# Reordering of the per-slot schedule of the scan phase on the tensor, scalar, GpSimd and vector engines, with new waits for the shared PSUM buffers xb and zb

A Trainium2 kernel in raw Bass, reviewed for correctness before it was run.

## The reference

~~~python
import numpy as np
import jax
import jax.numpy as jnp
def _softmax(x, axis=-1):
    return jax.nn.softmax(x, axis=axis)
def _gelu(x):
    return jax.nn.gelu(x, approximate=True)
def _silu(x):
    return jax.nn.silu(x)
def _sigmoid(x):
    return jax.nn.sigmoid(x)
def _layernorm(x, axis=-1, eps=1e-05):
    m = jnp.mean(x, axis=axis, keepdims=True)
    v = jnp.var(x, axis=axis, keepdims=True)
    return (x - m) / jnp.sqrt(v + eps)
def _scatter_add(tgt, idx, src, axis=0):
    return tgt.at[idx].add(src)
def _segment_sum(src, seg, n):
    return jax.ops.segment_sum(src, seg, n)
kernel_name = 'mk_prb_d1_jaxref_r8_455eb1'
def setup_inputs(seed: int=0):
    np.random.seed(seed)
    _w = jnp.asarray
    def _L0_attn_setup():
        import jax, jax.numpy as jnp
        import numpy as np
        HID = 512
        NH = 128
        HD = 64
        DIN = NH * HD
        G = 8
        N = 128
        K = 4
        CS = 32
        EPS = 1e-05
        GROUP_SIZE = DIN // G
        CONV_DIM = DIN + 2 * G * N
        PROJ = DIN + CONV_DIM + NH
        def segment_sum(x):
            k = x.shape[-1]
            xe = jnp.broadcast_to(x[..., None], x.shape + (k,))
            xe = jnp.where(jnp.tril(jnp.ones((k, k), bool), -1), xe, 0.0)
            s = jnp.cumsum(xe, axis=-2)
            return jnp.where(jnp.tril(jnp.ones((k, k), bool), 0), s, -jnp.inf)
        key = jax.random.key(seed)
        ks = jax.random.split(key, 9)
        std = 0.02
        return {'hidden_states': jax.random.normal(ks[0], (2, 256, HID), jnp.float32), 'in_proj_w': jax.random.normal(ks[1], (PROJ, HID), jnp.float32) * std, 'conv_w': jax.random.normal(ks[2], (CONV_DIM, 1, K), jnp.float32) * 0.1, 'conv_b': jax.random.normal(ks[3], (CONV_DIM,), jnp.float32) * 0.01, 'dt_bias': jax.random.uniform(ks[4], (NH,), jnp.float32, -4.0, -2.0), 'A_log': jnp.log(jax.random.uniform(ks[5], (NH,), jnp.float32, 1.0, 16.0)), 'D': jnp.ones((NH,), jnp.float32), 'norm_w': jnp.ones((DIN,), jnp.float32), 'out_proj_w': jax.random.normal(ks[8], (HID, DIN), jnp.float32) * std}
    _L0_attn_in = _L0_attn_setup()
    def _L0_ffn_setup():
        import jax, jax.numpy as jnp
        import numpy as np
        DIM = 512
        INTER = 1792
        SPARSITY = 32
        RANK = 16
        key = jax.random.key(seed)
        ks = jax.random.split(key, 5)
        B, T = (32, 1)
        x = jax.random.normal(ks[0], (B, T, DIM), dtype=jnp.float32)
        c1_w = jax.random.normal(ks[1], (RANK, DIM), dtype=jnp.float32) * (1.0 / np.sqrt(DIM))
        c2_w = jax.random.normal(ks[2], (INTER, RANK), dtype=jnp.float32) * (1.0 / np.sqrt(RANK))
        w1 = jax.random.normal(ks[3], (INTER, DIM), dtype=jnp.float32) * (1.0 / np.sqrt(DIM))
        w2t = jax.random.normal(ks[4], (INTER, DIM), dtype=jnp.float32) * (1.0 / np.sqrt(INTER))
        return {'x': x, 'c1_w': c1_w, 'c2_w': c2_w, 'w1': w1, 'w2t': w2t}
    _L0_ffn_in = _L0_ffn_setup()
    _d = {'L0_attn_hidden_states': _L0_attn_in['hidden_states'], 'L0_attn_in_proj_w': _L0_attn_in['in_proj_w'], 'L0_attn_conv_w': _L0_attn_in['conv_w'], 'L0_attn_conv_b': _L0_attn_in['conv_b'], 'L0_attn_dt_bias': _L0_attn_in['dt_bias'], 'L0_attn_A_log': _L0_attn_in['A_log'], 'L0_attn_D': _L0_attn_in['D'], 'L0_attn_norm_w': _L0_attn_in['norm_w'], 'L0_attn_out_proj_w': _L0_attn_in['out_proj_w'], 'L0_ffn_c1_w': _L0_ffn_in['c1_w'], 'L0_ffn_c2_w': _L0_ffn_in['c2_w'], 'L0_ffn_w1': _L0_ffn_in['w1'], 'L0_ffn_w2t': _L0_ffn_in['w2t']}
    _x0 = _d['L0_attn_hidden_states']
    _d['L0_attn_hidden_states'] = jax.random.normal(jax.random.fold_in(jax.random.key(seed), 1), (1, 1024, 512), dtype=_x0.dtype)
    del _x0
    return _d
def reference(L0_attn_hidden_states, L0_attn_in_proj_w, L0_attn_conv_w, L0_attn_conv_b, L0_attn_dt_bias, L0_attn_A_log, L0_attn_D, L0_attn_norm_w, L0_attn_out_proj_w, L0_ffn_c1_w, L0_ffn_c2_w, L0_ffn_w1, L0_ffn_w2t):
    def _L0_attn_ref(hidden_states, in_proj_w, conv_w, conv_b, dt_bias, A_log, D, norm_w, out_proj_w):
        import jax, jax.numpy as jnp
        import numpy as np
        HID = 512
        NH = 128
        HD = 64
        DIN = NH * HD
        G = 8
        N = 128
        K = 4
        CS = 32
        EPS = 1e-05
        GROUP_SIZE = DIN // G
        CONV_DIM = DIN + 2 * G * N
        PROJ = DIN + CONV_DIM + NH
        def segment_sum(x):
            k = x.shape[-1]
            xe = jnp.broadcast_to(x[..., None], x.shape + (k,))
            xe = jnp.where(jnp.tril(jnp.ones((k, k), bool), -1), xe, 0.0)
            s = jnp.cumsum(xe, axis=-2)
            return jnp.where(jnp.tril(jnp.ones((k, k), bool), 0), s, -jnp.inf)
        b, l, _ = hidden_states.shape
        zxbcdt = hidden_states @ in_proj_w.T
        gate = zxbcdt[..., :DIN]
        xBC = zxbcdt[..., DIN:DIN + CONV_DIM]
        dt = zxbcdt[..., DIN + CONV_DIM:]
        conv = jax.lax.conv_general_dilated(jnp.transpose(xBC, (0, 2, 1)), conv_w, (1,), [(K - 1, 0)], feature_group_count=CONV_DIM, dimension_numbers=('NCH', 'OIH', 'NCH'))
        xBC = jax.nn.silu(jnp.transpose(conv + conv_b[None, :, None], (0, 2, 1)))
        x = xBC[..., :DIN].reshape(b, l, NH, HD)
        B = xBC[..., DIN:DIN + G * N].reshape(b, l, G, N)
        C = xBC[..., DIN + G * N:].reshape(b, l, G, N)
        B = jnp.repeat(B, NH // G, axis=2)
        C = jnp.repeat(C, NH // G, axis=2)
        A = -jnp.exp(A_log)
        dt = jax.nn.softplus(dt + dt_bias)
        pad = (CS - l % CS) % CS
        def padl(t):
            return jnp.pad(t, [(0, 0), (0, pad)] + [(0, 0)] * (t.ndim - 2))
        D_res = D[None, None, :, None] * padl(x)
        xs = x * dt[..., None]
        Adt = A[None, None, :] * dt
        nc = (l + pad) // CS
        def chunk(t):
            return padl(t).reshape((b, nc, CS) + t.shape[2:])
        xs, B, C = (chunk(xs), chunk(B), chunk(C))
        Ac = jnp.transpose(chunk(Adt), (0, 3, 1, 2))
        A_cumsum = jnp.cumsum(Ac, axis=-1)
        L = jnp.exp(segment_sum(Ac))
        Gm = jnp.einsum('bcihn,bcjhn->bhcij', C, B)
        Y_diag = jnp.einsum('bhcij,bcjhd->bcihd', Gm * L, xs)
        decay_states = jnp.exp(A_cumsum[..., -1:] - A_cumsum)
        states = jnp.einsum('bckhn,bhck,bckhd->bchdn', B, decay_states, xs)
        A_tail = jnp.pad(A_cumsum[..., -1], ((0, 0), (0, 0), (1, 0)))
        decay_chunk = jnp.exp(segment_sum(A_tail))
        states = jnp.concatenate([jnp.zeros_like(states[:, :1]), states], axis=1)
        new_states = jnp.einsum('bhzc,bchdn->bzhdn', decay_chunk, states)
        states = new_states[:, :-1]
        state_decay = jnp.exp(A_cumsum)
        Y_off = jnp.einsum('bckhn,bchdn,bhck->bckhd', C, states, state_decay)
        y = (Y_diag + Y_off).reshape(b, l + pad, NH, HD) + D_res
        y = y[:, :l].reshape(b, l, DIN)
        y = y * jax.nn.silu(gate)
        yg = y.reshape(b, l, G, GROUP_SIZE)
        var = jnp.mean(yg * yg, axis=-1, keepdims=True)
        y = (yg * jax.lax.rsqrt(var + EPS)).reshape(b, l, DIN) * norm_w
        return y @ out_proj_w.T
    def _L0_ffn_ref(x, c1_w, c2_w, w1, w2t):
        import jax, jax.numpy as jnp
        import numpy as np
        DIM = 512
        INTER = 1792
        SPARSITY = 32
        RANK = 16
        B, T, M = x.shape
        xf = x.reshape(B * T, M)
        inter = xf @ c1_w.T @ c2_w.T
        n_blocks = INTER // SPARSITY
        blk = inter.reshape(B * T, n_blocks, SPARSITY)
        idx = jnp.argmax(blk, axis=-1) + jnp.arange(0, INTER, SPARSITY)
        w1_g = w1[idx]
        w2_g = w2t[idx]
        h = jax.nn.relu(jnp.einsum('bkm,bm->bk', w1_g, xf))
        out = jnp.einsum('bk,bkm->bm', h, w2_g)
        return out.reshape(B, T, M)
    x = L0_attn_hidden_states
    xn = _layernorm(x, axis=-1)
    x = x + _L0_attn_ref(xn, L0_attn_in_proj_w, L0_attn_conv_w, L0_attn_conv_b, L0_attn_dt_bias, L0_attn_A_log, L0_attn_D, L0_attn_norm_w, L0_attn_out_proj_w) + _L0_ffn_ref(xn, L0_ffn_c1_w, L0_ffn_c2_w, L0_ffn_w1, L0_ffn_w2t)
    return x
_drawn_inputs = setup_inputs
def setup_inputs(seed=0):
    import zlib
    import numpy as np
    out = dict(_drawn_inputs(seed))
    spreads = {'L0_attn_D': (1.0, 0.2), 'L0_attn_norm_w': (1.0, 0.2)}
    factors = {}
    for name, (base, spread) in spreads.items():
        noise = np.random.default_rng([zlib.crc32(name.encode()), seed]).standard_normal(out[name].shape)
        drawn = base * np.exp(spread * noise) if base else spread * noise
        out[name] = jnp.asarray(drawn.astype(out[name].dtype))
    for name, factor in factors.items():
        out[name] = (out[name] * factor).astype(out[name].dtype)
    return out
~~~

## The kernel before

This version passed the check below.

Parts that the change does not touch are left out, as marked.

~~~python
from contextlib import ExitStack
import concourse.bass as bass
from concourse import mybir
F32 = mybir.dt.float32
BF16 = mybir.dt.bfloat16
ALU = mybir.AluOpType
ACT = mybir.ActivationFunctionType
AX = mybir.AxisListType
P = 128
L = 1024
HID = 512
KT = HID // P
NH = 128
HD = 64
DIN = NH * HD
G = 8
N = 128
CW = 4
HG = NH // G
GC = HG * HD
XT = GC // P
WT = XT + 2
HALVES = 2
TH = L // HALVES
CH = TH // P
NT = L // P
EPS = 1e-5
INTER = 1792
BLK = 32
NB = INTER // BLK
RANK = 16
FT = INTER // P
FN = INTER // 4
TABS = 4
CREDIT = 4
TILES = [([0, 1], [2]), ([3], []), ([4], []), ([5], []), ([6], [7]), ([8], [9])]
SLOTS = CH + 2
def bc(ap, axis, shape):
    return ap.unsqueeze(axis).broadcast_to(shape)
def build(nc, hidden, wz, wx, wdt, cw, cb, dt_bias, a_log, d_skip, norm_w, wout, c1, c2, w1, w2, out):
    sets = ExitStack()
    with sets:
        def sb(ctx, name, shape, dt=F32):
            return ctx.enter_context(nc.sbuf_tensor(name, shape, dt))
        def pb(ctx, name, shape, dt=F32):
            return ctx.enter_context(nc.psum_tensor(name, shape, dt))
        def sem(name):
            return sets.enter_context(nc.semaphore(name))
        cs_dram = nc.dram_tensor("cs_scratch", [NT, NH, P], F32, kind="Internal").ap()
        tab_dram = nc.dram_tensor("tab_scratch", [HALVES, G, P, TABS * CH * HG], F32, kind="Internal").ap()
        cst_dram = nc.dram_tensor("csj_scratch", [HALVES, G, P, CH * HG], F32, kind="Internal").ap()
        state_dram = nc.dram_tensor("state_scratch", [G, P, GC], F32, kind="Internal").ap()
        rest_dram = nc.dram_tensor("rest_scratch", [P, CH * HID], F32, kind="Internal").ap()
        halo_dram = nc.dram_tensor("halo_scratch", [G, P, WT * (CW - 1)], F32, kind="Internal").ap()
# ... lines 55 to 64 left out
def prologue(nc, sb, sem, banks, acc, xnT, ident, upper, epsc, hidden, wdt, dt_bias, a_log, c1, c2, w1, w2,
             cs_dram, tab_dram, cst_dram, rest_dram):
    TT = G * HG
    with ExitStack() as ctx:
# ... lines 69 to 128 left out
        def _(sp):
            for t in range(NT):
                sp.dma_start(residual(t), hidden[t * P:(t + 1) * P, :]).then_inc(s_hid[t], 16)
            sp.dma_start(wdts[:], wdt).then_inc(s_w["dt"], 16)
            sp.dma_start(dtb[:], bc(dt_bias, 0, [P, NH])).then_inc(s_w["dt"], 16)
            sp.dma_start(aneg[:], bc(a_log, 0, [P, NH])).then_inc(s_w["dt"], 16)
            sp.dma_start(c1s[:], c1).then_inc(s_w["c"], 16)
            sp.dma_start(c2s[:], c2).then_inc(s_w["c"], 16)
# ... lines 137 to 151 left out
        def _(pool):
            pool.memset(ident[:], 0.0).then_inc(s_pool, 1)
            pool.memset(upper[:], 1.0).then_inc(s_pool, 1)
            pool.memset(epsc[:], EPS).then_inc(s_const, 1)
# ... lines 156 to 163 left out
        def _(act):
# ... lines 165 to 167 left out
            for t in range(NT):
                act.wait_ge(s_xt, t + 1)
                act.activation(xnT[:, :, t * P:(t + 1) * P],
                               banks[t % 2][:, 0:HID].rearrange("p (k c) -> p k c", k=KT),
                               ACT.Copy).then_inc(s_xnT, 1)
            act.wait_ge(s_w["dt"], 48)
            act.activation(aneg[:], aneg[:], ACT.Exp).then_inc(s_dact, 1)
# ... lines 175 to 178 left out
            for half in range(2):
                act.wait_ge(s_r, half + 1)
                act.activation(tT[:, half * 512:(half + 1) * 512], banks[3][0:RANK, half * 512:(half + 1) * 512],
                               ACT.Copy).then_inc(s_rc, 1)
            for half in range(HALVES):
                act.wait_ge(s_csm, NT + half + 1)
                act.activation(csT[:, half * CH:(half + 1) * CH, :],
                               banks[1][:, half * 512:(half + 1) * 512].rearrange("p (t c) -> p t c", t=CH),
                               ACT.Copy).then_inc(s_csT, 1)
            for half in range(HALVES):
                c0, c1_ = half * CH, (half + 1) * CH
# ... lines 190 to 196 left out
            for t in range(NT):
                for b in range(2):
# ... lines 199 to 201 left out
                    act.activation(hmT[:, 7 * b:7 * b + 7, :],
                                   banks[b][:, 0:7 * P].rearrange("p (f c) -> p f c", f=7),
                                   ACT.Copy).then_inc(s_htc, 1)
        @block.vector
        def _(dve):
# ... lines 207 to 214 left out
            for t in range(NT):
                if t >= 2:
                    dve.wait_ge(s_xt, t - 1)
                dve.tensor_scalar(xn[:, t % 2, :], residual(t), mv[:, t, 0:1], rstd[:, t:t + 1],
                                  ALU.subtract, ALU.mult).then_inc(s_xn, 1)
            dve.wait_ge(s_w["dt"], 48)
            for half in range(2):
                dve.wait_ge(s_dtm, half + 1)
                dve.tensor_tensor(v[:, half * CH:(half + 1) * CH, :],
                                  high[:, half * 512:(half + 1) * 512].rearrange("p (t h) -> p t h", t=CH),
                                  bc(dtb[:], 1, [P, CH, NH]), ALU.add).then_inc(s_v, 1)
            dve.wait_ge(s_v, 2)
            dve.scalar_tensor_tensor(out=av[:], in0=v[:], scalar=-1.0, in1=v[:], op0=ALU.mult,
                                     op1=ALU.min).then_inc(s_sp, 1)
            dve.wait_ge(s_dact, 2)
            dve.tensor_scalar(tot[:], av[:], 1.0, None, ALU.add).then_inc(s_v, 1)
            dve.wait_ge(s_v, 3)
            dve.tensor_scalar(cs[:], tot[:], 1.0, None, ALU.subtract).then_inc(s_sp, 1)
            dve.wait_ge(s_sp, 2)
            dve.tensor_scalar(dt[:], cs[:], 0.0, None, ALU.is_equal).then_inc(s_v, 1)
            dve.wait_ge(s_v, 4)
            dve.tensor_tensor(cs[:], cs[:], dt[:], ALU.add).then_inc(s_v, 1)
            dve.wait_ge(s_v, 5)
            dve.reciprocal(cs[:], cs[:]).then_inc(s_v, 1)
            dve.wait_ge(s_dact, 3)
            dve.tensor_tensor(tot[:], tot[:], dt[:], ALU.add).then_inc(s_v, 1)
            dve.wait_ge(s_v, 7)
            dve.tensor_tensor(tot[:], tot[:], av[:], ALU.mult).then_inc(s_v, 1)
            dve.wait_ge(s_v, 8)
            dve.tensor_tensor(tot[:], tot[:], cs[:], ALU.mult).then_inc(s_v, 1)
            dve.wait_ge(s_v, 9)
            dve.scalar_tensor_tensor(out=dt[:], in0=v[:], scalar=0.0, in1=tot[:], op0=ALU.max,
                                     op1=ALU.add).then_inc(s_v, 1)
            dve.wait_ge(s_v, 10)
            dve.scalar_tensor_tensor(out=v[:], in0=dt[:], scalar=-1.0, in1=bc(aneg[:], 1, [P, NT, NH]),
                                     op0=ALU.mult, op1=ALU.mult).then_inc(s_sp, 1)
            for t in range(NT):
                dve.wait_ge(s_csm, t + 1)
# ... lines 253 to 270 left out
            for t in range(NT):
# ... lines 272 to 286 left out
                dve.wait_ge(s_m, 6 * t + 2)
                dve.tensor_tensor(sel[:], sel[:], bc(ramp[:], 1, [P, NB, BLK]), ALU.mult).then_inc(s_m, 1)
                dve.wait_ge(s_m, 6 * t + 3)
                dve.tensor_reduce(mx[:, 1, :], sel[:], AX.X, ALU.max).then_inc(s_m, 1)
                dve.wait_ge(s_m, 6 * t + 4)
                dve.tensor_tensor(sel[:], sel[:], bc(mx[:, 1, :], 2, [P, NB, BLK]), ALU.is_equal).then_inc(s_m, 1)
                dve.wait_ge(s_h, t + 1)
                dve.wait_ge(s_m, 6 * t + 5)
# ... lines 295 to 303 left out
                dve.wait_ge(s_xn, NT)
                dve.tensor_tensor(residual(t), banks[2][:, 0:HID], residual(t), ALU.add).then_inc(s_add, 1)
        @block.tensor
        def _(pe):
# ... lines 308 to 378 left out
def scan(nc, sb, sem, banks, acc, xnT, ident, upper, epsc, wz, wx, cw, cb, d_skip, norm_w, wout,
         cs_dram, tab_dram, cst_dram, rest_dram, state_dram, halo_dram, out):
    with ExitStack() as ctx:
# ... lines 382 to 394 left out
        M = [sb(ctx, f"M{b}", [P, HG, P]) for b in range(2)]
# ... lines 396 to 455 left out
        def _(sp):
            sp.sem_inc(d_state_out, 16)
            def load_tile(w0, par, nhalf, g, t):
                w = par * WT + t
                sp.wait_ge(tile_mm, done(w0, t - 4))
                sp.dma_start(wxs[:, w % 4], wx[g * WT + t]).then_inc(d_wx[w % 4], 16)
            def load_conv(g, par, nhalf, w0):
                sp.wait_ge(tile_conv, done(w0, -1))
                sp.dma_start(cws[:, par], cw[g]).then_inc(d_cw[par], 16)
# ... lines 465 to 467 left out
            def load_tab(g, par, half):
                sp.dma_start(tab[:, par].rearrange("p a c h -> p (a c h)"), tab_dram[half, g]).then_inc(d_tab[par], 16)
                sp.dma_start(csj[:, par].rearrange("p c h -> p (c h)"), cst_dram[half, g]).then_inc(d_tab[par], 16)
                sp.dma_start(dsk[:, par], bc(d_skip[g], 0, [P, HG])).then_inc(d_tab[par], 16)
            def load_cs(q0, half, g, c):
                sp.wait_ge(m_lo, done(q0, c - 2))
# ... lines 474 to 482 left out
            load_cs(0, 0, 0, 0)
            sp.dma_start(wzs[:], wz[0]).then_inc(d_wz, 16)
            def body(half, i, p, nhalf):
                pair, u, q0, w0 = counts(sp, half, i, p)
                g = i * 2 + p
                ng = group_of_next(half, i, p)
                more = nhalf < HALVES
                for s in range(SLOTS):
# ... lines 491 to 493 left out
                    if s == 0:
# ... lines 495 to 497 left out
                        if half == 1:
                            sp.wait_ge(st_up, done(q0, -1))
                            sp.dma_start(state[:, 0], state_dram[g]).then_inc(d_state_in, 16)
                    if s == 0 and half == 0:
                        sp.wait_ge(tile_tap, done(w0, -1))
# ... lines 503 to 511 left out
                    if s == 2 and more:
                        sp.wait_ge(o_acc, done(q0, -1))
                        load_tab(ng, 1 - p, nhalf)
                    if s < CH - 1:
                        load_cs(q0, half, g, s + 1)
                    elif s == CH - 1 and more:
                        load_cs(q0 + CH, nhalf, ng, 0)
                        sp.wait_ge(z_mm, done(q0, CH - 1))
                        sp.dma_start(wzs[:], wz[ng]).then_inc(d_wz, 16)
                    elif s == CH + 1 and half == 0:
                        sp.wait_ge(st_up, done(q0, CH - 1))
                        sp.dma_start(state_dram[g], state[:, 0]).then_inc(d_state_out, 16)
                if isinstance(g, int) and g == G - 1:
                    sp.wait_ge(o_acc, done(q0, CH - 1))
                    sp.dma_start(out[half * TH:(half + 1) * TH, :].rearrange("(c p) n -> p c n", p=P),
                                 acc[:]).then_inc(d_out, 16)
# ... lines 528 to 535 left out
        def _(pe):
# ... lines 537 to 546 left out
            def body(half, i, p, nhalf):
                pair, u, q0, w0 = counts(pe, half, i, p)
                npair = pair if p == 0 else pair + 1
                def project_next(ts):
                    if nhalf < HALVES:
                        for t in ts:
                            project(npair, w0, 1 - p, nhalf, t)
                for s in range(SLOTS):
                    if s < CH:
                        tok = slice(s * P, (s + 1) * P)
                        if s == 0:
                            pe.wait_ge(tile_silu, done(w0, 1 - WT))
                        pe.wait_ge(y_dg, done(q0, max(s - 2, -1)))
                        pe.wait_ge(g_cp, done(q0, s - 1))
                        pe.matmul(yb[:, 0:P], xT[p][:, 0, tok], xT[p][:, 1, tok], start=True, stop=True)
                        pe.transpose(yb[:, P:2 * P], xT[p][:, 0, tok], ident[:]).then_inc(g_mm, 1)
                    project_next(TILES[s][0])
                    if s >= 2:
                        c = s - 2
                        pe.wait_ge(y_gate, done(q0, c))
                        pe.wait_ge(st_up, done(q0, c))
                        pe.wait_ge(x_tok, done(q0, min(s - 1, CH - 1)))
                        for k in range(XT):
                            last = pe.transpose(xb[:, k * P:(k + 1) * P], y[:, c % 2, k * P:(k + 1) * P], ident[:])
                        last.then_inc(yt_mm, 1)
                    if 1 <= s <= CH:
                        c = s - 1
# ... lines 574 to 577 left out
                        for h in range(HG):
                            cols = slice(h * HD, (h + 1) * HD)
                            for m, x in ((0, 0), (0, 1), (1, 0)):
                                last = pe.matmul(yb[:, cols], Mp[:, m, h, :], xdp[:, c % 2, x, cols],
                                                 start=m + x == 0, stop=m == 1)
                        last.then_inc(yd_mm, 1)
                    if s >= 2:
                        c = s - 2
                        pe.wait_ge(yT_cp, done(q0, c))
                        pe.wait_ge(y_off, done(q0, c))
                        pe.wait_ge(z_gate, done(q0, min(s - 1, CH - 1)))
                        if c == 0:
                            pe.wait_ge(wo_norm, u + 1)
                        for k in range(XT):
                            last = pe.matmul(zb[:, 0:HID], yT[:, k, :], wos[:, k, :], start=k == 0, stop=k == XT - 1)
                        last.then_inc(o_mm, 1)
                    if s < CH:
                        pe.wait_ge(yT_cp, done(q0, max(s - 2, -1)))
                        pe.wait_ge(x_tok, done(q0, s - 1))
                        if s == 0:
                            pe.wait_ge(tile_silu, done(w0, -1))
                        for k in range(XT):
                            last = pe.transpose(xb[:, k * P:(k + 1) * P], xT[p][:, 2 + k, tok], ident[:])
                        last.then_inc(xt_mm, 1)
                    project_next(TILES[s][1])
                    if s < CH:
                        pe.wait_ge(o_acc, done(q0, max(s - 2, -1)))
                        pe.wait_ge(z_gate, done(q0, s - 1))
                        if s == 0:
                            pe.wait_ge(d_wz, (u + 1) * 16)
                        t = half * CH + s
                        for b in range(2):
                            for k in range(KT):
                                last = pe.matmul(zb[:, b * 512:(b + 1) * 512], xnT[:, k, t * P:(t + 1) * P],
                                                 wzs[:, k, b * 512:(b + 1) * 512], start=k == 0, stop=k == KT - 1)
                        last.then_inc(z_mm, 1)
                    if 1 <= s <= CH:
                        c = s - 1
                        tok = slice(c * P, (c + 1) * P)
                        pe.wait_ge(x_dec, done(q0, c))
                        pe.wait_ge(g_cp, done(q0, c))
                        if s < CH:
                            pe.wait_ge(x_tok, done(q0, s))
                        else:
                            pe.wait_ge(yT_cp, done(q0, c - 1))
                        for b in range(2):
                            last = pe.matmul(xb[:, b * 512:(b + 1) * 512], gb[:, c % 2, 1, :],
                                             xdec[:, c % 2, b * 512:(b + 1) * 512], start=True, stop=True)
                        last.then_inc(st_mm, 1)
                        if c == 0:
                            if half == 0:
                                pe.wait_ge(st_zero, u + 1)
                            else:
                                pe.wait_ge(d_state_in, (u + (1 - G)) * 16)
                        else:
                            pe.wait_ge(st_up, done(q0, c - 1))
                        if s < CH:
                            pe.wait_ge(z_gate, done(q0, s))
                        else:
                            pe.wait_ge(o_acc, done(q0, c - 1))
                        for b in range(2):
                            last = pe.matmul(zb[:, b * 512:(b + 1) * 512], xT[p][:, 1, tok],
                                             state[:, c % 2, b * 512:(b + 1) * 512], start=True, stop=True)
                        last.then_inc(yo_mm, 1)
            units(pe, body, lambda t: project(0, 0, 0, 0, t))
        @block.scalar
        def _(act):
            for s in (tile_raw, tile_silu, z_gate, x_tok, m_exp, y_sq, y_rn, yT_cp, m_hi):
                act.sem_inc(s, CREDIT)
            act.wait_ge(halo_zero, 1)
            def copy_raw(w0, par, t):
                w = par * WT + t
                act.wait_ge(tile_mm, done(w0, t))
                act.wait_ge(tile_conv, done(w0, t - 2))
                act.wait_ge(tile_tap, done(w0, t - 2))
                act.activation(raw[:, w % 2, CW - 1:], tileb[:, (w % 2) * 512:(w % 2) * 512 + TH],
                               ACT.Copy).then_inc(tile_raw, 1)
            def silu_tile(w0, q0, par, t):
                w = par * WT + t
                act.wait_ge(tile_conv, done(w0, t))
                if q0 is not None:
                    act.wait_ge(yo_mm, done(q0, -1))
                act.activation(xT[par][:, t, :], conv[:, w % 2, :], ACT.Silu).then_inc(tile_silu, 1)
            def decay(q0, c):
                act.wait_ge(m_min, done(q0, c))
                act.activation(M[c % 2][:], M[c % 2][:], ACT.Exp).then_inc(m_exp, 1)
            def first(t):
                copy_raw(0, 0, t)
                silu_tile(0, None, 0, t)
                if t == WT - 1:
                    decay(0, 0)
            def body(half, i, p, nhalf):
                pair, u, q0, w0 = counts(act, half, i, p)
                more = nhalf < HALVES
                for s in range(SLOTS):
                    if more:
                        for t in TILES[s][0]:
                            copy_raw(w0, 1 - p, t)
                    if s >= 2:
                        c = s - 2
                        act.wait_ge(yt_mm, done(q0, c))
                        act.wait_ge(o_mm, done(q0, c - 1))
                        act.activation(yT[:].rearrange("p k c -> p (k c)"), xb[:], ACT.Copy).then_inc(yT_cp, 1)
                    if more:
                        for t in TILES[s][0]:
                            silu_tile(w0, q0, 1 - p, t)
                    if s < CH:
                        act.wait_ge(m_mul, done(q0, s))
                        act.wait_ge(yd_mm, done(q0, s - 1))
                        act.activation(Mp[:, 0], M[s % 2][:], ACT.Copy).then_inc(m_hi, 1)
                        act.wait_ge(xt_mm, done(q0, s))
                        act.wait_ge(y_dg, done(q0, s - 2))
                        act.wait_ge(y_sum, done(q0, s - 2))
                        act.activation(xtok[:, s % 2], xb[:], ACT.Copy).then_inc(x_tok, 1)
                    if more:
                        for t in TILES[s][1]:
                            copy_raw(w0, 1 - p, t)
                    if s < CH:
                        act.wait_ge(z_mm, done(q0, s))
                        act.wait_ge(y_gate, done(q0, s - 2))
                        act.activation(gates[:, s % 2], zb[:], ACT.Silu).then_inc(z_gate, 1)
                    if more:
                        for t in TILES[s][1]:
                            silu_tile(w0, q0, 1 - p, t)
                    if 1 <= s <= CH:
                        c = s - 1
                        act.wait_ge(y_gate, done(q0, c))
                        act.wait_ge(o_acc, done(q0, c - 4))
                        act.activation(junk[:], y[:, c % 2], ACT.Square, accum_out=ssq[:, c:c + 1]).then_inc(y_sq, 1)
                        act.wait_ge(y_sq, done(q0, c))
                        act.activation(rn[:, c:c + 1], ssq[:, c:c + 1], ACT.Ln, scale=1.0 / GC,
                                       bias=epsc[:, 0:1]).then_inc(rn_step, 1)
                        act.wait_ge(rn_step, q0 + (c + 1))
                        act.activation(rn[:, c:c + 1], rn[:, c:c + 1], ACT.Exp, scale=-0.5).then_inc(y_rn, 1)
                    if s < CH - 1:
                        decay(q0, s + 1)
                    elif s == CH and more:
                        decay(q0 + CH, 0)
            units(act, body, first)
        @block.gpsimd
        def _(pool):
            for s in (tile_tap, m_sub, x_dec, x_d, y_sum):
                pool.sem_inc(s, CREDIT)
            pool.memset(raw[:], 0.0).then_inc(halo_zero, 1)
            pool.wait_ge(halo_zero, 1)
            def ready(eng):
                eng.sem_inc(passed, 1)
            def tap(pair, w0, par, half, t):
                w = par * WT + t
                if t == 0:
# ... lines 728 to 730 left out
                pool.wait_ge(tile_raw, done(w0, t))
                pool.wait_ge(tile_silu, done(w0, t - 2))
                ready(pool)
                if half == 0:
                    pool.tensor_copy(halo[:, par, t, :], raw[:, w % 2, TH:])
                else:
                    pool.tensor_copy(raw[:, w % 2, 0:CW - 1], halo[:, par, t, :])
                pool.tensor_scalar(conv[:, w % 2], raw[:, w % 2, CW - 1:], cws[:, par, t, CW - 1:CW],
                                   cbs[:, par, t:t + 1], ALU.mult, ALU.add).then_inc(tile_tap, 1)
            def subtract(u, q0, par, c):
                pool.wait_ge(d_cs[c % 2], (u * (CH // 2) + (c // 2 + 1)) * 16)
                pool.tensor_tensor(M[c % 2][:], M[c % 2][:], bc(csj[:, par, c], 2, [P, HG, P]),
                                   ALU.subtract).then_inc(m_sub, 1)
            def first(t):
                tap(0, 0, 0, 0, t)
                if t == WT - 1:
                    pool.wait_ge(d_tab[0], 48)
                    subtract(0, 0, 0, 0)
            def body(half, i, p, nhalf):
                pair, u, q0, w0 = counts(pool, half, i, p)
                npair = pair if p == 0 else pair + 1
                more = nhalf < HALVES
                for s in range(SLOTS):
                    if s == 0:
                        if half == 0:
                            pool.wait_ge(st_up, done(q0, -1))
                            pool.wait_ge(d_state_out, (u + 1) * 16)
                            ready(pool)
                            pool.memset(state[:, 0], 0.0).then_inc(st_zero, 1)
                    if more:
                        for t in TILES[s][0]:
                            tap(npair, w0, 1 - p, nhalf, t)
                    if s < CH - 1:
                        subtract(u, q0, p, s + 1)
                    elif s == CH and more:
                        pool.wait_ge(d_tab[1 - p], (npair + 1) * 48)
                        subtract(u + 1, q0 + CH, 1 - p, 0)
                    if s < CH:
                        pool.wait_ge(x_tok, done(q0, s))
                        pool.wait_ge(st_mm, done(q0, s - 2))
                        pool.tensor_tensor(xdec[:, s % 2].rearrange("p (h d) -> p h d", h=HG),
                                           xtok[:, s % 2].rearrange("p (h d) -> p h d", h=HG),
                                           bc(tab[:, p, 2, s], 2, [P, HG, HD]), ALU.mult).then_inc(x_dec, 1)
                        pool.wait_ge(x_dt, done(q0, s))
                        pool.wait_ge(x_dec, done(q0, s))
                        pool.tensor_tensor(xtok[:, s % 2].rearrange("p (h d) -> p h d", h=HG),
                                           xtok[:, s % 2].rearrange("p (h d) -> p h d", h=HG),
                                           bc(dsk[:, p], 2, [P, HG, HD]), ALU.mult).then_inc(x_d, 1)
                    if more:
                        for t in TILES[s][1]:
                            tap(npair, w0, 1 - p, nhalf, t)
                    if 1 <= s <= CH:
                        c = s - 1
                        pool.wait_ge(y_off, done(q0, c))
                        pool.wait_ge(y_dg, done(q0, c))
                        pool.tensor_tensor(y[:, c % 2], y[:, c % 2], xtok[:, c % 2], ALU.add).then_inc(y_sum, 1)
                    if s == 1:
                        pool.wait_ge(d_wo, (u + 1) * 32)
                        ready(pool)
                        for k in range(XT):
                            last = pool.tensor_scalar(wos[:, k, :], wos[:, k, :], nws[:, k:k + 1], 1.0,
                                                      ALU.mult, ALU.mult)
                        last.then_inc(wo_norm, 1)
            units(pool, body, first)
        @block.vector
        def _(dve):
            for s in (tile_conv, g_cp, x_dt, m_mul, st_up, y_off, y_dg, y_gate, o_acc,
                      m_min, m_lo, x_hi, x_lo):
                dve.sem_inc(s, CREDIT)
            def convolve(w0, par, t):
                w = par * WT + t
                dve.wait_ge(tile_tap, done(w0, t))
                for k in range(CW - 1):
                    if k:
                        dve.wait_ge(conv_step, w0 * 2 + (2 * t + k))
                    last = dve.scalar_tensor_tensor(out=conv[:, w % 2], in0=raw[:, w % 2, k:k + TH],
                                                    scalar=cws[:, par, t, k:k + 1], in1=conv[:, w % 2],
                                                    op0=ALU.mult, op1=ALU.add)
                    last.then_inc(conv_step if k < CW - 2 else tile_conv, 1)
            def bound(q0, c):
                dve.wait_ge(m_sub, done(q0, c))
                dve.tensor_scalar(M[c % 2][:], M[c % 2][:], 0.0, None, ALU.min).then_inc(m_min, 1)
            def add_out(q0, half, c):
                if half == 1:
                    dve.wait_ge(d_acc_in, 16)
                dve.wait_ge(o_mm, done(q0, c))
                dve.wait_ge(y_rn, done(q0, c))
                dve.wait_ge(o_acc, done(q0, c - 1))
                dve.scalar_tensor_tensor(out=acc[:, c, :], in0=zb[:, 0:HID], scalar=rn[:, c:c + 1],
                                         in1=acc[:, c, :], op0=ALU.mult, op1=ALU.add).then_inc(o_acc, 1)
            def first(t):
                convolve(0, 0, t)
                if t == WT - 1:
                    bound(0, 0)
            def body(half, i, p, nhalf):
                pair, u, q0, w0 = counts(dve, half, i, p)
                more = nhalf < HALVES
                for s in range(SLOTS):
                    if s < CH:
                        if s == 0:
                            dve.wait_ge(d_tab[p], (pair + 1) * 48)
                        dve.wait_ge(g_mm, done(q0, s))
                        dve.wait_ge(st_mm, done(q0, s - 2))
                        dve.tensor_tensor(gb[:, s % 2].rearrange("p a c -> p (a c)"), yb[:, 0:2 * P],
                                          upper[:].rearrange("p a c -> p (a c)"), ALU.mult).then_inc(g_cp, 1)
                    if s < CH:
                        dve.wait_ge(m_exp, done(q0, s))
                        dve.wait_ge(g_cp, done(q0, s))
                        dve.tensor_tensor(M[s % 2][:], M[s % 2][:], bc(gb[:, s % 2, 0, :], 1, [P, HG, P]),
                                          ALU.mult).then_inc(m_mul, 1)
                    if more:
                        for t in TILES[s][0]:
                            convolve(w0, 1 - p, t)
                    if 1 <= s <= CH:
                        c = s - 1
                        if c == 0 and half == 0:
                            dve.wait_ge(st_zero, u + 1)
                        if c == 0 and half == 1:
                            dve.wait_ge(d_state_in, (u + (1 - G)) * 16)
                        dve.wait_ge(st_up, done(q0, c - 1))
                        dve.wait_ge(yo_mm, done(q0, c - 1))
                        dve.tensor_tensor(state[:, (c + 1) % 2].rearrange("p (h d) -> p h d", h=HG),
                                          state[:, c % 2].rearrange("p (h d) -> p h d", h=HG),
                                          bc(tab[:, p, 3, c], 2, [P, HG, HD]), ALU.mult).then_inc(st_dec, 1)
                        dve.wait_ge(yd_mm, done(q0, c))
                        dve.wait_ge(x_d, done(q0, c))
                        dve.tensor_tensor(xtok[:, c % 2], yb[:], xtok[:, c % 2], ALU.add).then_inc(y_dg, 1)
                    if s >= 2:
                        add_out(q0, half, s - 2)
                    if s < CH:
                        dve.wait_ge(m_hi, done(q0, s))
                        dve.tensor_tensor(Mp[:, 1], M[s % 2][:], Mp[:, 0], ALU.subtract).then_inc(m_lo, 1)
                        dve.wait_ge(x_tok, done(q0, s))
                        dve.wait_ge(x_lo, done(q0, s - 1))
                        dve.tensor_tensor(xdt[:].rearrange("p (h d) -> p h d", h=HG),
                                          xtok[:, s % 2].rearrange("p (h d) -> p h d", h=HG),
                                          bc(tab[:, p, 0, s], 2, [P, HG, HD]), ALU.mult).then_inc(x_dt, 1)
                        dve.wait_ge(x_dt, done(q0, s))
                        dve.wait_ge(yd_mm, done(q0, s - 2))
                        dve.tensor_copy(xdp[:, s % 2, 0], xdt[:]).then_inc(x_hi, 1)
                        dve.wait_ge(x_hi, done(q0, s))
                        dve.tensor_tensor(xdp[:, s % 2, 1], xdt[:], xdp[:, s % 2, 0], ALU.subtract).then_inc(x_lo, 1)
                    if more:
                        for t in TILES[s][1]:
                            convolve(w0, 1 - p, t)
                    if 1 <= s <= CH:
                        c = s - 1
                        dve.wait_ge(st_mm, done(q0, c))
                        dve.wait_ge(st_dec, q0 + (c + 1))
                        dve.tensor_tensor(state[:, (c + 1) % 2], xb[:], state[:, (c + 1) % 2],
                                          ALU.add).then_inc(st_up, 1)
                        dve.wait_ge(yo_mm, done(q0, c))
                        dve.wait_ge(yt_mm, done(q0, c - 2))
                        dve.wait_ge(y_sq, done(q0, c - 2))
                        dve.tensor_tensor(y[:, c % 2].rearrange("p (h d) -> p h d", h=HG),
                                          zb[:].rearrange("p (h d) -> p h d", h=HG),
                                          bc(tab[:, p, 1, c], 2, [P, HG, HD]), ALU.mult).then_inc(y_off, 1)
                    if s < CH - 1:
                        bound(q0, s + 1)
                    elif s == CH and more:
                        bound(q0 + CH, 0)
                    if 1 <= s <= CH:
                        c = s - 1
                        dve.wait_ge(y_sum, done(q0, c))
                        dve.wait_ge(z_gate, done(q0, c))
                        dve.tensor_tensor(y[:, c % 2], y[:, c % 2], gates[:, c % 2], ALU.mult).then_inc(y_gate, 1)
            units(dve, body, first)
def kernel(**inputs):
    import numpy as np
    import concourse.bacc as bacc
    from concourse.bass_utils import run_bass_kernel_spmd
    def arr(name):
        return np.asarray(inputs["L0_" + name])
    w = arr("attn_in_proj_w")
    def by_group(a):
        rest = a.shape[1:]
        x = a[:DIN].reshape(G, XT, P, *rest)
        b = a[DIN:DIN + G * N].reshape(G, 1, P, *rest)
        c = a[DIN + G * N:DIN + 2 * G * N].reshape(G, 1, P, *rest)
        return np.concatenate([b, c, x], axis=1)
    conv_dim = DIN + 2 * G * N
    arrays = {
        "hidden": arr("attn_hidden_states").reshape(L, HID),
        "wz": w[:DIN].reshape(G, GC, KT, P).transpose(0, 3, 2, 1),
        "wx": by_group(w[DIN:DIN + conv_dim]).reshape(G * WT, P, KT, P).transpose(0, 3, 2, 1),
        "wdt": w[DIN + conv_dim:].reshape(NH, KT, P).transpose(2, 1, 0),
        "cw": by_group(arr("attn_conv_w").reshape(conv_dim, CW)).transpose(0, 2, 1, 3),
        "cb": by_group(arr("attn_conv_b")).transpose(0, 2, 1),
        "dt_bias": arr("attn_dt_bias"),
        "a_log": arr("attn_A_log"),
        "d_skip": arr("attn_D").reshape(G, HG),
        "norm_w": arr("attn_norm_w").reshape(G, XT, P).transpose(0, 2, 1),
        "wout": arr("attn_out_proj_w").reshape(HID, G, XT, P).transpose(1, 3, 2, 0),
        "c1": arr("ffn_c1_w").reshape(RANK, KT, P).transpose(2, 1, 0),
        "c2": arr("ffn_c2_w").transpose(1, 0),
        "w1": arr("ffn_w1").reshape(INTER, KT, P).transpose(2, 1, 0),
# ... lines 927 to 930 left out
    args = [nc.dram_tensor(k, v.shape, mybir.dt.from_np(v.dtype), kind="ExternalInput").ap() for k, v in arrays.items()]
    out = nc.dram_tensor("out", (L, HID), F32, kind="ExternalOutput").ap()
# ... lines 933 to 936 left out
~~~

## The change

Each slot of the scan now finishes the previous chunk's state and off-diagonal matmuls before it transposes x and computes the gate projection for the new chunk. The PSUM buffers `xb` and `zb` therefore pass from user to user in a new order, and the waits name the new last reader: `st_up` before the x transposes and `y_off` before the gate matmuls. ScalarE, GpSimd and VectorE are rearranged to match, with the square and rsqrt work moved one slot later, so that the state and output chain is not held behind the next chunk's loads.

~~~diff
--- before.py
+++ after.py
@@ -590,37 +590,17 @@
                             pe.wait_ge(wo_norm, u + 1)
                         for k in range(XT):
                             last = pe.matmul(zb[:, 0:HID], yT[:, k, :], wos[:, k, :], start=k == 0, stop=k == XT - 1)
                         last.then_inc(o_mm, 1)
-                    if s < CH:
-                        pe.wait_ge(yT_cp, done(q0, max(s - 2, -1)))
-                        pe.wait_ge(x_tok, done(q0, s - 1))
-                        if s == 0:
-                            pe.wait_ge(tile_silu, done(w0, -1))
-                        for k in range(XT):
-                            last = pe.transpose(xb[:, k * P:(k + 1) * P], xT[p][:, 2 + k, tok], ident[:])
-                        last.then_inc(xt_mm, 1)
-                    project_next(TILES[s][1])
-                    if s < CH:
-                        pe.wait_ge(o_acc, done(q0, max(s - 2, -1)))
-                        pe.wait_ge(z_gate, done(q0, s - 1))
-                        if s == 0:
-                            pe.wait_ge(d_wz, (u + 1) * 16)
-                        t = half * CH + s
-                        for b in range(2):
-                            for k in range(KT):
-                                last = pe.matmul(zb[:, b * 512:(b + 1) * 512], xnT[:, k, t * P:(t + 1) * P],
-                                                 wzs[:, k, b * 512:(b + 1) * 512], start=k == 0, stop=k == KT - 1)
-                        last.then_inc(z_mm, 1)
                     if 1 <= s <= CH:
                         c = s - 1
                         tok = slice(c * P, (c + 1) * P)
                         pe.wait_ge(x_dec, done(q0, c))
                         pe.wait_ge(g_cp, done(q0, c))
-                        if s < CH:
-                            pe.wait_ge(x_tok, done(q0, s))
+                        if s == 1:
+                            pe.wait_ge(x_tok, done(q0, 0))
                         else:
-                            pe.wait_ge(yT_cp, done(q0, c - 1))
+                            pe.wait_ge(yT_cp, done(q0, s - 2))
                         for b in range(2):
                             last = pe.matmul(xb[:, b * 512:(b + 1) * 512], gb[:, c % 2, 1, :],
                                              xdec[:, c % 2, b * 512:(b + 1) * 512], start=True, stop=True)
                         last.then_inc(st_mm, 1)
@@ -630,16 +610,38 @@
                             else:
                                 pe.wait_ge(d_state_in, (u + (1 - G)) * 16)
                         else:
                             pe.wait_ge(st_up, done(q0, c - 1))
-                        if s < CH:
-                            pe.wait_ge(z_gate, done(q0, s))
+                        if s == 1:
+                            pe.wait_ge(z_gate, done(q0, 0))
                         else:
-                            pe.wait_ge(o_acc, done(q0, c - 1))
+                            pe.wait_ge(o_acc, done(q0, s - 2))
                         for b in range(2):
                             last = pe.matmul(zb[:, b * 512:(b + 1) * 512], xT[p][:, 1, tok],
                                              state[:, c % 2, b * 512:(b + 1) * 512], start=True, stop=True)
                         last.then_inc(yo_mm, 1)
+                    if s < CH:
+                        if s:
+                            pe.wait_ge(st_up, done(q0, s - 1))
+                        else:
+                            pe.wait_ge(yT_cp, done(q0, -1))
+                            pe.wait_ge(tile_silu, done(w0, -1))
+                        for k in range(XT):
+                            last = pe.transpose(xb[:, k * P:(k + 1) * P], xT[p][:, 2 + k, tok], ident[:])
+                        last.then_inc(xt_mm, 1)
+                    project_next(TILES[s][1])
+                    if s < CH:
+                        if s:
+                            pe.wait_ge(y_off, done(q0, s - 1))
+                        else:
+                            pe.wait_ge(o_acc, done(q0, -1))
+                            pe.wait_ge(d_wz, (u + 1) * 16)
+                        t = half * CH + s
+                        for b in range(2):
+                            for k in range(KT):
+                                last = pe.matmul(zb[:, b * 512:(b + 1) * 512], xnT[:, k, t * P:(t + 1) * P],
+                                                 wzs[:, k, b * 512:(b + 1) * 512], start=k == 0, stop=k == KT - 1)
+                        last.then_inc(z_mm, 1)
             units(pe, body, lambda t: project(0, 0, 0, 0, t))
         @block.scalar
         def _(act):
             for s in (tile_raw, tile_silu, z_gate, x_tok, m_exp, y_sq, y_rn, yT_cp, m_hi):
@@ -677,39 +679,40 @@
                         c = s - 2
                         act.wait_ge(yt_mm, done(q0, c))
                         act.wait_ge(o_mm, done(q0, c - 1))
                         act.activation(yT[:].rearrange("p k c -> p (k c)"), xb[:], ACT.Copy).then_inc(yT_cp, 1)
-                    if more:
-                        for t in TILES[s][0]:
-                            silu_tile(w0, q0, 1 - p, t)
                     if s < CH:
                         act.wait_ge(m_mul, done(q0, s))
                         act.wait_ge(yd_mm, done(q0, s - 1))
                         act.activation(Mp[:, 0], M[s % 2][:], ACT.Copy).then_inc(m_hi, 1)
-                        act.wait_ge(xt_mm, done(q0, s))
-                        act.wait_ge(y_dg, done(q0, s - 2))
-                        act.wait_ge(y_sum, done(q0, s - 2))
-                        act.activation(xtok[:, s % 2], xb[:], ACT.Copy).then_inc(x_tok, 1)
-                    if more:
-                        for t in TILES[s][1]:
-                            copy_raw(w0, 1 - p, t)
-                    if s < CH:
-                        act.wait_ge(z_mm, done(q0, s))
-                        act.wait_ge(y_gate, done(q0, s - 2))
-                        act.activation(gates[:, s % 2], zb[:], ACT.Silu).then_inc(z_gate, 1)
-                    if more:
-                        for t in TILES[s][1]:
-                            silu_tile(w0, q0, 1 - p, t)
-                    if 1 <= s <= CH:
-                        c = s - 1
+                    if s >= 2:
+                        c = s - 2
                         act.wait_ge(y_gate, done(q0, c))
                         act.wait_ge(o_acc, done(q0, c - 4))
                         act.activation(junk[:], y[:, c % 2], ACT.Square, accum_out=ssq[:, c:c + 1]).then_inc(y_sq, 1)
                         act.wait_ge(y_sq, done(q0, c))
                         act.activation(rn[:, c:c + 1], ssq[:, c:c + 1], ACT.Ln, scale=1.0 / GC,
                                        bias=epsc[:, 0:1]).then_inc(rn_step, 1)
                         act.wait_ge(rn_step, q0 + (c + 1))
                         act.activation(rn[:, c:c + 1], rn[:, c:c + 1], ACT.Exp, scale=-0.5).then_inc(y_rn, 1)
+                    if more:
+                        for t in TILES[s][0]:
+                            silu_tile(w0, q0, 1 - p, t)
+                    if s < CH:
+                        act.wait_ge(xt_mm, done(q0, s))
+                        act.wait_ge(y_dg, done(q0, s - 2))
+                        act.wait_ge(y_sum, done(q0, s - 2))
+                        act.activation(xtok[:, s % 2], xb[:], ACT.Copy).then_inc(x_tok, 1)
+                    if more:
+                        for t in TILES[s][1]:
+                            copy_raw(w0, 1 - p, t)
+                    if more:
+                        for t in TILES[s][1]:
+                            silu_tile(w0, q0, 1 - p, t)
+                    if s < CH:
+                        act.wait_ge(z_mm, done(q0, s))
+                        act.wait_ge(y_gate, done(q0, s - 2))
+                        act.activation(gates[:, s % 2], zb[:], ACT.Silu).then_inc(z_gate, 1)
                     if s < CH - 1:
                         decay(q0, s + 1)
                     elif s == CH and more:
                         decay(q0 + CH, 0)
@@ -764,8 +767,16 @@
                         subtract(u, q0, p, s + 1)
                     elif s == CH and more:
                         pool.wait_ge(d_tab[1 - p], (npair + 1) * 48)
                         subtract(u + 1, q0 + CH, 1 - p, 0)
+                    if 1 <= s <= CH:
+                        c = s - 1
+                        pool.wait_ge(y_off, done(q0, c))
+                        pool.wait_ge(y_dg, done(q0, c))
+                        pool.tensor_tensor(y[:, c % 2], y[:, c % 2], xtok[:, c % 2], ALU.add).then_inc(y_sum, 1)
+                    if more:
+                        for t in TILES[s][1]:
+                            tap(npair, w0, 1 - p, nhalf, t)
                     if s < CH:
                         pool.wait_ge(x_tok, done(q0, s))
                         pool.wait_ge(st_mm, done(q0, s - 2))
                         pool.tensor_tensor(xdec[:, s % 2].rearrange("p (h d) -> p h d", h=HG),
@@ -775,16 +786,8 @@
                         pool.wait_ge(x_dec, done(q0, s))
                         pool.tensor_tensor(xtok[:, s % 2].rearrange("p (h d) -> p h d", h=HG),
                                            xtok[:, s % 2].rearrange("p (h d) -> p h d", h=HG),
                                            bc(dsk[:, p], 2, [P, HG, HD]), ALU.mult).then_inc(x_d, 1)
-                    if more:
-                        for t in TILES[s][1]:
-                            tap(npair, w0, 1 - p, nhalf, t)
-                    if 1 <= s <= CH:
-                        c = s - 1
-                        pool.wait_ge(y_off, done(q0, c))
-                        pool.wait_ge(y_dg, done(q0, c))
-                        pool.tensor_tensor(y[:, c % 2], y[:, c % 2], xtok[:, c % 2], ALU.add).then_inc(y_sum, 1)
                     if s == 1:
                         pool.wait_ge(d_wo, (u + 1) * 32)
                         ready(pool)
                         for k in range(XT):
@@ -854,13 +857,26 @@
                                           bc(tab[:, p, 3, c], 2, [P, HG, HD]), ALU.mult).then_inc(st_dec, 1)
                         dve.wait_ge(yd_mm, done(q0, c))
                         dve.wait_ge(x_d, done(q0, c))
                         dve.tensor_tensor(xtok[:, c % 2], yb[:], xtok[:, c % 2], ALU.add).then_inc(y_dg, 1)
+                    if s < CH:
+                        dve.wait_ge(m_hi, done(q0, s))
+                        dve.tensor_tensor(Mp[:, 1], M[s % 2][:], Mp[:, 0], ALU.subtract).then_inc(m_lo, 1)
                     if s >= 2:
                         add_out(q0, half, s - 2)
-                    if s < CH:
-                        dve.wait_ge(m_hi, done(q0, s))
-                        dve.tensor_tensor(Mp[:, 1], M[s % 2][:], Mp[:, 0], ALU.subtract).then_inc(m_lo, 1)
+                    if 1 <= s <= CH:
+                        c = s - 1
+                        dve.wait_ge(st_mm, done(q0, c))
+                        dve.wait_ge(st_dec, q0 + (c + 1))
+                        dve.tensor_tensor(state[:, (c + 1) % 2], xb[:], state[:, (c + 1) % 2],
+                                          ALU.add).then_inc(st_up, 1)
+                        dve.wait_ge(yo_mm, done(q0, c))
+                        dve.wait_ge(yt_mm, done(q0, c - 2))
+                        dve.wait_ge(y_sq, done(q0, c - 2))
+                        dve.tensor_tensor(y[:, c % 2].rearrange("p (h d) -> p h d", h=HG),
+                                          zb[:].rearrange("p (h d) -> p h d", h=HG),
+                                          bc(tab[:, p, 1, c], 2, [P, HG, HD]), ALU.mult).then_inc(y_off, 1)
+                    if s < CH:
                         dve.wait_ge(x_tok, done(q0, s))
                         dve.wait_ge(x_lo, done(q0, s - 1))
                         dve.tensor_tensor(xdt[:].rearrange("p (h d) -> p h d", h=HG),
                                           xtok[:, s % 2].rearrange("p (h d) -> p h d", h=HG),
@@ -872,20 +888,8 @@
                         dve.tensor_tensor(xdp[:, s % 2, 1], xdt[:], xdp[:, s % 2, 0], ALU.subtract).then_inc(x_lo, 1)
                     if more:
                         for t in TILES[s][1]:
                             convolve(w0, 1 - p, t)
-                    if 1 <= s <= CH:
-                        c = s - 1
-                        dve.wait_ge(st_mm, done(q0, c))
-                        dve.wait_ge(st_dec, q0 + (c + 1))
-                        dve.tensor_tensor(state[:, (c + 1) % 2], xb[:], state[:, (c + 1) % 2],
-                                          ALU.add).then_inc(st_up, 1)
-                        dve.wait_ge(yo_mm, done(q0, c))
-                        dve.wait_ge(yt_mm, done(q0, c - 2))
-                        dve.wait_ge(y_sq, done(q0, c - 2))
-                        dve.tensor_tensor(y[:, c % 2].rearrange("p (h d) -> p h d", h=HG),
-                                          zb[:].rearrange("p (h d) -> p h d", h=HG),
-                                          bc(tab[:, p, 1, c], 2, [P, HG, HD]), ALU.mult).then_inc(y_off, 1)
                     if s < CH - 1:
                         bound(q0, s + 1)
                     elif s == CH and more:
                         bound(q0 + CH, 0)
~~~

## The check

The check is the build for the chip, then a run in the instruction-level simulator with its race detector on. The run must end, and the outputs must be finite and agree with the reference within bounds. The ways it can end:

A. it passes
B. a data race: two accesses to the same memory (SBUF, PSUM or DRAM) that nothing orders, a PSUM bank conflict among them
C. a semaphore race: a wait that different increments can meet, or an increment or clear that is not ordered with a wait and can change what the wait sees
D. deadlock or hang: instructions wait on each other for ever, whether the build finds the cycle, the simulator stops, or the run times out
E. NaN or inf turns up in an output or on the way
F. wrong values: finite, but they differ from the reference by more than the check allows
G. a read of memory that was never written or still holds another tile's data, or an access out of bounds
H. the build refuses the kernel: no space, an operand or instruction that the hardware rules do not allow, or a check of the builder such as low-precision accumulation
I. the chip stops the program with an error

## The review, before the run

**Order inside a slot.** For slot s the tensor engine now runs G(s), y transposes(s-2), Yd(s-1), Out(s-2), states(s-1), Yoff(s-1), x transposes(s), Z(s).

**xb.** The order is y transposes, states, x transposes.
- States waits `yT_cp(s-2)`, or `x_tok(0)` at s=1.
- The x transposes wait `st_up(s-1)`.
- The next y transposes wait `x_tok(s-1)` and `st_up`.
- At s=0 the wait is `yT_cp(-1)`. The previous unit's `x_tok(3)` and `st_up(3)` were already passed in its slots 4 and 5.

This is safe.

**zb.** The order is Out, Yoff, Z.
- Yoff waits `o_acc(s-2)`, or `z_gate(0)` at s=1.
- Z waits `y_off(s-1)`.
- Out waits `z_gate(min(s-1,3))` and `y_off(s-2)`.
- At s=0 Z waits `o_acc(-1)`.

The dropped `z_gate(s-1)` wait is covered by Out for s≥2 and by Yoff at s=1. This is safe.

**Other buffers.**
- `y[c%2]` is rewritten only after `yt_mm(c-2)` and `y_sq(c-2)`.
- `xtok` is rewritten after `y_dg(s-2)` and `y_sum(s-2)`.
- `gates` is rewritten after `y_gate(s-2)`.
- `xdec` and `gb` are rewritten after `st_mm(s-2)`, and `Mp` after `yd_mm(s-1)`.
- `xT[1-p]` is rewritten after `yo_mm(-1)`, which follows the last x transposes in tensor-engine order.
- `ssq` and `rn` are guarded by `o_acc(c-4)`.

All are safe.

**Deadlock, traced at s=2.**
- `yT_cp(0)` waits for `yt_mm(0)` and for `o_mm(-1)`, which is earlier work.
- `m_hi(2)` needs `m_mul(2)` and `yd_mm(1)`, and `y_rn(0)` follows it.
- `o_mm(0)` and `y_rn(0)` release `o_acc(0)`, which lets Yoff(1) run.
- `st_up(1)` releases `xt_mm(2)`, then `x_tok(2)` and `x_dt(2)`.
- `y_off(1)` releases `y_sum(1)` and Z(2).

No cycle appears. In slot 0, `silu_tile(2)` now precedes `z_gate(0)`. It needs convolve(2), which needs `x_tok(0)` and tap(2), and both come from earlier work. In slot 4, project(7) waits behind `o_acc(2)`, which needs `y_rn(2)` and `o_mm(2)`, and both are earlier. Every increment still fires as often as before, so the counts hold.

**Indices (least trust).** The Python name `tok` is set in two places in the tensor engine's body. The G block sets `tok = slice(s * P, (s + 1) * P)`. The states/Yoff block sets `tok = slice(c * P, (c + 1) * P)` with `c = s - 1`.

In the old order the x transposes ran between the two, so they saw chunk s. They now come after the second assignment and still read `xT[p][:, 2 + k, tok]`, with no new assignment before them.

| s | tok in the x transposes | wanted |
|---|---|---|
| 0 | 0:128 | 0:128 |
| 1 | 0:128 | 128:256 |
| 2 | 128:256 | 256:384 |
| 3 | 256:384 | 384:512 |

In every group and both halves, chunks 1 to 3 get the previous chunk's x. B, C, dt, decay and gate belong to the right chunk, so Yd, the states and the D skip term all combine mismatched tokens. The carried state is wrong too. Chunk 3's x is never used.

The Z matmul escapes because it computes its own `t = half * CH + s`. G runs before the reassignment, and Yoff wants c.

**Will the check see it?** Every slice lies inside `xT[p]`, and that data was written and waited for (`tile_silu(-1)`), so neither memory nor race checks should object. Values stay finite. After group RMS normalisation, 8192 terms times weights of spread 0.02 give an attention output of about 1.8 per element. Only tokens 0 to 127 escape entirely. From token 128 on the error is of the same order as the output, far beyond rounding.

**Numerics and operands.** No dtype, shape or accumulation flag changed. Nothing new should trouble the build.

A 1%, B 2%, C 1%, D 2%, E 0.5%, F 92%, G 0.5%, H 0.5%, I 0.5%.

Forecast: F.

## The result

The version gave wrong values.

~~~text
output 0 (1, 1024, 512): relative error 1.062e+00 (under 2e-2 is asked for); farthest at (0, 136, 81): 7.437103271484375 for -5.718924522399902
~~~

## The repair

A later version passed the same check. Against the failing version:

~~~diff
--- before.py
+++ after.py
@@ -587,19 +587,19 @@
                         pe.wait_ge(y_off, done(q0, c))
                         pe.wait_ge(z_gate, done(q0, min(s - 1, CH - 1)))
                         if c == 0:
                             pe.wait_ge(wo_norm, u + 1)
                         for k in range(XT):
                             last = pe.matmul(zb[:, 0:HID], yT[:, k, :], wos[:, k, :], start=k == 0, stop=k == XT - 1)
                         last.then_inc(o_mm, 1)
                     if 1 <= s <= CH:
                         c = s - 1
-                        tok = slice(c * P, (c + 1) * P)
+                        before = slice(c * P, (c + 1) * P)
                         pe.wait_ge(x_dec, done(q0, c))
                         pe.wait_ge(g_cp, done(q0, c))
                         if s == 1:
                             pe.wait_ge(x_tok, done(q0, 0))
                         else:
                             pe.wait_ge(yT_cp, done(q0, s - 2))
                         for b in range(2):
                             last = pe.matmul(xb[:, b * 512:(b + 1) * 512], gb[:, c % 2, 1, :],
                                              xdec[:, c % 2, b * 512:(b + 1) * 512], start=True, stop=True)
@@ -610,19 +610,19 @@
                             else:
                                 pe.wait_ge(d_state_in, (u + (1 - G)) * 16)
                         else:
                             pe.wait_ge(st_up, done(q0, c - 1))
                         if s == 1:
                             pe.wait_ge(z_gate, done(q0, 0))
                         else:
                             pe.wait_ge(o_acc, done(q0, s - 2))
                         for b in range(2):
-                            last = pe.matmul(zb[:, b * 512:(b + 1) * 512], xT[p][:, 1, tok],
+                            last = pe.matmul(zb[:, b * 512:(b + 1) * 512], xT[p][:, 1, before],
                                              state[:, c % 2, b * 512:(b + 1) * 512], start=True, stop=True)
                         last.then_inc(yo_mm, 1)
                     if s < CH:
                         if s:
                             pe.wait_ge(st_up, done(q0, s - 1))
                         else:
                             pe.wait_ge(yT_cp, done(q0, -1))
                             pe.wait_ge(tile_silu, done(w0, -1))
                         for k in range(XT):
~~~

## Which parts matter

Each of these was run through the same check:

- only the part of the repair at lines 596 to 596 (from `tok = slice(c * P, (c + 1) * P)`) of the failing version: passed the check

## Why

**The fault.** `tok` is an ordinary Python name, rebound while the program is emitted. In the tensor engine's body the G block sets `tok = slice(s * P, (s + 1) * P)`. Later in the same slot the states/Yoff block sets `tok = slice(c * P, (c + 1) * P)` with `c = s - 1`.

Before the change, the x transposes stood between these two assignments and read chunk s. The change moved them below the second one without touching their operand: `pe.transpose(xb[:, k * P:(k + 1) * P], xT[p][:, 2 + k, tok], ident[:])`.

- At s = 0 the second block is skipped, so the slice is 0:128, as wanted.
- At s = 1, 2 and 3 the slices are 0:128, 128:256 and 256:384, where 128:256, 256:384 and 384:512 were wanted.

`xtok` therefore holds the previous chunk's x in three chunks of four, for every group and both halves. It feeds `xdec`, `xdt` and the D skip term. The Z matmul computes its own `t`, so in those three chunks the gate is right while x is not.

**The message.** Token 136 is in chunk 1 of half 0, row 8, so its skip term used the x of token 8. That fits the wrong sign reported there.

The size fits too. With the norm before it, attention is about sqrt(8192) * 0.02 = 1.8 per element, slightly more with `norm_w`. Unrelated values in 6 of 8 chunks give an error near sqrt(2) * 1.8 * sqrt(0.75) = 2.2. The output is near sqrt(1 + 1.8²) = 2.1, counting the residual and ignoring the small FFN. The ratio is a little above 1, against the reported 1.062e+00. The metric's formula is not shown, so this is agreement and not proof.

No memory or race report came because the slices lie inside `xT[p]`, in data already written and waited for.

**The repair.** Line 596, `tok = slice(c * P, (c + 1) * P)`, becomes `before = ...`. `tok` then still means chunk s at the x transposes. This is the cure, and alone it passed the check.

**The second line.** The Yoff matmul changes from `xT[p][:, 1, tok]` to `xT[p][:, 1, before]`. It plays no part in the failure, because in the failing version Yoff read the right chunk.

It is still needed for correctness once line 596 is renamed. Without it, `tok` at Yoff is chunk s for s = 1 to 3, so c = 0, 1 and 2 use the C of the next chunk. At s = 4 no G block runs, `tok` is left from s = 3, and c = 3 comes out right.

The one-line run passed with that error in it, so the check does not see it. Rough numbers from the inputs say why:

- The conv output is about sqrt(512) * 0.02 * 0.2 = 0.09, and SiLU makes it about 0.045.
- C·B over 128 terms is about sqrt(128) * 0.045² = 0.023, and dt is about 0.05.
- One earlier token thus weighs roughly 0.001 of an x value, before decay.

The skip term weighs about 1. By this estimate most of the reported error comes through `D` times the wrong x, and a wrong C stays below 2e-2.

**Not settled.** No run shows the error of the one-line version, or the separate shares of skip, diagonal and state terms. The estimate above is not run. The new waits are unchanged in the repaired version, which passed, so they did not cause the failure.

## On a chip

Yes: a chip would give the same wrong output, because the wrong slice is fixed in the source operand of the x transposes of s = 1 to 3 when the program is built, and the access is in bounds and ordered. This rests on the code; no chip run is shown.

## The review in hindsight

The forecast of F was right, and so was the cause. The deciding step was to follow a Python name and not only semaphores: "They now come after the second assignment and still read `xT[p][:, 2 + k, tok]`, with no new assignment before them." The table of slices for s = 0 to 3 then made it certain.

Two further steps separated F from the other letters. The review noted that every slice is inside data already waited for, which ruled out race and memory reports. It also estimated the attention output at about 1.8 per element, enough to predict an error as large as the output.

Its statement that "Only tokens 0 to 127 escape entirely" agrees with the farthest point at token 136. The claims that the new waits on `xb` and `zb` are safe were borne out by the repaired version, which keeps them and passed. One sentence overstates: "From token 128 on the error is of the same order as the output" does not hold for tokens 512 to 639. They are chunk 0 of half 1, whose x is right, and they are wrong through the carried state, which the estimate above makes small.

## What to carry to other kernels

When blocks of an unrolled kernel body are moved past each other, list every Python name they assign and read, and check which assignment each use now sees; the race detector cannot object to a wrong slice that is in bounds and ordered. Give slices of different chunks different names, as the repair does with `before`. After a rename, check every remaining use by reading: here the check passed with only the first line changed, although the Yoff matmul then read the wrong chunk of C for c = 0, 1 and 2.
